# A change to a kernel

A Trainium2 kernel in Tile for eight cores. Each change is traced through the code before it is run; then its result is given, and at the end why.

## The inputs

From the reference program:

~~~python
kernel_name = 'mk_decoder_postln_d1_seqx_r4_3d5645'
~~~

The reference program's inputs, by name, type and shape, before any split over the cores:

~~~text
x: bfloat16 [8, 512, 256]
ctx_768: bfloat16 [8, 512, 192]
L0_attn_Wq: bfloat16 [256, 512]
L0_attn_Wk: bfloat16 [256, 512]
L0_attn_Wv: bfloat16 [256, 512]
L0_attn_Wo: bfloat16 [512, 256]
L0_attn_bo: bfloat16 [256]
L0_xattn_Wq: bfloat16 [256, 256]
L0_xattn_Wk: bfloat16 [192, 256]
L0_xattn_Wv: bfloat16 [192, 256]
L0_xattn_Wo: bfloat16 [256, 256]
L0_xattn_bo: bfloat16 [256]
L0_ffn_U1: bfloat16 [256, 64]
L0_ffn_V1: bfloat16 [64, 1024]
L0_ffn_b1: bfloat16 [1024]
L0_ffn_U2: bfloat16 [1024, 64]
L0_ffn_V2: bfloat16 [64, 256]
L0_ffn_b2: bfloat16 [256]
~~~

## The kernel

This version passes the check below.

~~~python
import concourse.bass as bass
import concourse.tile as tile
from concourse import mybir
from concourse.libnrt import PhysicalAddress, get_dma_mask_from_physical, logical_to_physical_core_id
from concourse.masks import make_identity
BF = mybir.dt.bfloat16
F32 = mybir.dt.float32
ACT = mybir.ActivationFunctionType
ALU = mybir.AluOpType
AX = mybir.AxisListType
ENG = mybir.EngineType
SYNC = mybir.DependencyInfo(mybir.DependencyClass.Sync, mybir.DependencyReason.DATA)
BODY = (ENG.PE, ENG.Activation, ENG.DVE, ENG.Pool, ENG.SP)
def input_shard_spec():
    b = ("core_a", "core_b", "hbm")
    return {"x": (b, None, None), "ctx_768": (b, None, None)}
def kernel(tc, ins, outs):
    nc = tc.nc
    out = outs[0]
    mm = nc.tensor.matmul
    with (
        tc.tile_pool(name="w", bufs=1) as wp,
        tc.tile_pool(name="s", bufs=2) as sp,
        tc.tile_pool(name="ps", bufs=1, space=bass.MemoryType.PSUM) as ps,
    ):
        def W(shape, name, dt=BF):
            return wp.tile(shape, dt, name=name)
        def S(shape, name, dt=BF, bufs=2):
            return sp.tile(shape, dt, name=name, bufs=bufs)
        five = ps.tile([128, 5, 512], F32, name="five")
        turn = [0]
        past, writer, reader = [], {}, {}
        tracked = [True]
        def touch(op, banks, write, also=()):
            if not tracked[0]:
                return
            ins = op.ins
            keep = [o for o, bs, w in past if (w or write) and not bs.isdisjoint(banks)] + [o.ins for o in also]
            for e in (ENG.PE, ENG.Activation, ENG.DVE):
                if e != ins.engine:
                    tc.declare_no_dep(ins, group=f"five {e}", keep=[o for o in keep if o.engine == e], reason="other bank")
            need = {}
            for b in banks:
                for o in (reader.get(b), None if write else writer.get(b)):
                    if o is not None:
                        need[o.name] = o
                if write:
                    writer[b] = ins
                    reader.pop(b, None)
                else:
                    reader[b] = ins
            for name in (n for n, o in need.items() if o.engine != ins.engine):
                tc.add_manual_dep(ins, name, SYNC, reason="same bank")
            tc.add_to_no_dep_group(f"five {ins.engine}", ins)
            past.append((ins, frozenset(banks), write))
        def big():
            turn[0] ^= 2
            return five[:, turn[0]:turn[0] + 2, :]
        def mid(shape, name, dt=F32):
            return ps.tile(shape, dt, name=name, tag="mid", bufs=3)
        ones = W([128, 128], "ones")
        nc.vector.memset(ones[:], 1.0)
        wide = ones[:].unsqueeze(1).to_broadcast([128, 4, 128])
        sel = W([128, 2], "sel")
        nc.vector.memset(sel[:], 0.0)
        nc.vector.memset(sel[0:64, 0:1], 1.0)
        nc.vector.memset(sel[64:128, 1:2], 1.0)
        zrow = W([1, 128], "zrow")
        nc.vector.memset(zrow[:], 0.0)
        ct = W([128, 4, 128], "ct")
        nc.vector.memset(ct[:], 0.0)
        pTs = [W([65, 128], f"pT{i}") for i in range(2)]
        qss = [W([65, 128], f"qs{i}") for i in range(4)]
        for b in pTs + qss:
            nc.vector.memset(b[64:65, :], 1.0)
        every = [W([128, 8, 256], f"every{t}") for t in range(4)]
        y3 = [W([128, 256], f"y3_{t}") for t in range(4)]
        xn = W([128, 4, 256], "xn")
        nc.sync.dma_start(out=xn[:], in_=ins["x"][0].rearrange("(t p) d -> p t d", p=128))
        def load(name, shape, rearr, eng, **kw):
            t = W(shape, name)
            eng.dma_start(out=t[:], in_=ins[name].rearrange(rearr, **kw))
            return t
        wk = load("L0_attn_Wk", [128, 2, 512], "(c p) h -> p c h", nc.sync, p=128)
        wv = load("L0_attn_Wv", [128, 2, 512], "(c p) h -> p c h", nc.sync, p=128)
        wq = load("L0_attn_Wq", [128, 2, 512], "(c p) h -> p c h", nc.sync, p=128)
        cn = W([128, 4, 192], "cn")
        nc.sync.dma_start(out=cn[:], in_=ins["ctx_768"][0].rearrange("(p t) d -> p t d", p=128))
        xwk = load("L0_xattn_Wk", [96, 2, 256], "(c p) h -> p c h", nc.sync, p=96)
        wo = load("L0_attn_Wo", [128, 4, 256], "(c p) h -> p c h", nc.sync, p=128)
        xwv = load("L0_xattn_Wv", [96, 2, 256], "(c p) h -> p c h", nc.sync, p=96)
        xwq = load("L0_xattn_Wq", [128, 2, 256], "(c p) h -> p c h", nc.sync, p=128)
        bo = W([128, 2, 256], "bo")
        nc.sync.dma_start(out=bo[:, 0, :], in_=ins["L0_attn_bo"][None, :].to_broadcast([128, 256]))
        nc.sync.dma_start(out=bo[:, 1, :], in_=ins["L0_xattn_bo"][None, :].to_broadcast([128, 256]))
        ident = W([128, 128], "ident")
        make_identity(nc, ident[:])
        ident = ident[:]
        mhalf = W([128, 1], "mhalf", F32)
        scr = W([128, 1], "scr", F32)
        nc.gpsimd.memset(mhalf[:], -0.5)
        nc.gpsimd.memset(scr[:], 1.0)
        nc.gpsimd.tensor_tensor(scr[:], scr[:], mhalf[:], ALU.pow)
        va = W([128, 4, 16, 17], "va")
        nc.gpsimd.memset(va[:], 1.0)
        u1 = W([128, 2, 128], "u1")
        nc.gpsimd.memset(u1[:], 0.0)
        u2 = W([128, 8, 128], "u2")
        nc.gpsimd.memset(u2[:], 0.0)
        xb = W([128, 4, 256], "xb", F32)
        nc.gpsimd.tensor_tensor(xb[:], xn[:], bo[:, 0:1, :].to_broadcast([128, 4, 256]), ALU.add)
        xwo = load("L0_xattn_Wo", [128, 2, 256], "(c p) h -> p c h", nc.gpsimd, p=128)
        nc.gpsimd.dma_start(out=u1[:, :, 0:64], in_=ins["L0_ffn_U1"].rearrange("(c p) h -> p c h", p=128))
        nc.gpsimd.dma_start(out=u2[:, :, 0:64], in_=ins["L0_ffn_U2"].rearrange("(c p) h -> p c h", p=128))
        v1 = W([65, 1024], "v1")
        nc.gpsimd.dma_start(out=v1[0:64, :], in_=ins["L0_ffn_V1"][:, :])
        nc.gpsimd.dma_start(out=v1[64:65, :], in_=ins["L0_ffn_b1"][None, :])
        v2 = W([65, 256], "v2")
        nc.gpsimd.dma_start(out=v2[0:64, :], in_=ins["L0_ffn_V2"][:, :])
        nc.gpsimd.dma_start(out=v2[64:65, :], in_=ins["L0_ffn_b2"][None, :])
        with tc.collective(replica_groups=[list(range(8))], shared_outs=[e[:] for e in every], sems=4) as cc:
            def send(t):
                for arm in tc.SwitchCoreId([ENG.Pool, ENG.SP], n=128):
                    rank = arm.logical % 8
                    root = logical_to_physical_core_id(arm.logical - rank)
                    pa = PhysicalAddress.from_phys(root)
                    mask = get_dma_mask_from_physical(arm.pa.phys, root)
                    cc.remote_dma(
                        every[t][:, rank, :], y3[t][:], remote_sem=cc.sems[t],
                        pid=pa.pnc, routing_id=pa.rid, dma_engine_mask=mask,
                    )
                    if rank == 0:
                        senders = [logical_to_physical_core_id(arm.logical + r) for r in range(8)]
                        total = sum(get_dma_mask_from_physical(p, root).bit_count() for p in senders)
                        cc.wait_inc(cc.sems[t], total, acquire=[every[t][:]])
                        nc.sync.dma_start(
                            out=out[:, t * 128:(t + 1) * 128, :].rearrange("r p d -> p r d"), in_=every[t][:]
                        )
            with tc.manual_schedule(engines={ENG.PE, ENG.Activation, ENG.DVE, ENG.Pool}):
                def idle(n):
                    for _ in range(n):
                        p = mid([128, 4, 128], "warm")
                        mm(p[:], ones[:], wide, start=True, stop=True)
                idle(6)
                masks = W([128, 8], "masks", F32)
                nc.vector.tensor_reduce(masks[:], ident.rearrange("p (h d) -> p h d", h=8), AX.X, ALU.add)
                maskb = W([128, 8], "maskb")
                nc.vector.tensor_copy(maskb[:], masks[:])
                xT = W([128, 2, 512], "xT")
                expk = W([128, 4, 512], "expk")
                eq = W([128, 4, 512], "eq")
                v = W([128, 4, 512], "v")
                for t in range(4):
                    p = mid([128, 2, 128], "xTp", BF)
                    for c in range(2):
                        nc.tensor.transpose(p[:, c, :], xn[:, t, c * 128:(c + 1) * 128], ident)
                    dst = xT[:, :, t * 128:(t + 1) * 128]
                    if t % 2:
                        nc.scalar.copy(dst, p[:])
                    else:
                        nc.vector.tensor_copy(dst, p[:])
                for t in range(4):
                    p = mid([128, 512], "kp")
                    for c in range(2):
                        mm(p[:], xT[:, c, t * 128:(t + 1) * 128], wk[:, c, :], start=c == 0, stop=c == 1)
                    nc.scalar.activation(expk[:, t, :], p[:], ACT.Exp)
                for tt in range(2):
                    p = big()
                    b0 = turn[0]
                    for i in range(2):
                        t = 2 * tt + i
                        for c in range(2):
                            touch(mm(p[:, i, :], xT[:, c, t * 128:(t + 1) * 128], wv[:, c, :], start=c == 0, stop=c == 1), {b0 + i}, True)
                    if tt:
                        touch(nc.vector.tensor_copy(v[:, 2:4, :], p), {b0, b0 + 1}, False)
                    else:
                        touch(nc.scalar.copy(v[:, 0:2, :], p), {b0, b0 + 1}, False)
                rk = W([128, 4], "rk", F32)
                def key_sums():
                    ksp = mid([128, 4], "ksp")
                    for j in range(4):
                        for t in range(4):
                            mm(ksp[:, j:j + 1], expk[:, t, j * 128:(j + 1) * 128], ones[:, 0:1], start=t == 0, stop=t == 3)
                    nc.vector.tensor_scalar(rk[:], ksp[:], 8.0, None, ALU.mult)
                    nc.vector.reciprocal(rk[:], rk[:])
                for j in range(4):
                    p = five[:, 4, :] if j == 3 else mid([128, 512], "qp")[:]
                    for c in range(2):
                        o = mm(p, wq[:, c, j * 128:(j + 1) * 128], xT[:, c, :], start=c == 0, stop=c == 1)
                        if j == 3:
                            touch(o, {4}, True)
                    o = nc.scalar.activation(eq[:, j, :], p, ACT.Exp)
                    if j == 3:
                        touch(o, {4}, False)
                key_sums()
                zr = W([128, 4, 8, 1], "zr")
                def contexts():
                    ctp = mid([128, 4, 128], "ctp")
                    for j in range(4):
                        for t in range(4):
                            sl = expk[:, t, j * 128:(j + 1) * 128]
                            mm(ctp[:, j, :], v[:, t, j * 128:(j + 1) * 128], sl, start=t == 0, stop=t == 3)
                    nc.vector.tensor_copy(ct[0:64, :, 0:64], ctp[0:64, :, 0:64])
                    nc.vector.tensor_copy(ct[64:128, :, 64:128], ctp[64:128, :, 64:128])
                def query_sums():
                    zp = mid([128, 4, 8], "zp")
                    for t in range(4):
                        for j in range(4):
                            mm(zp[:, t, 2 * j:2 * j + 2], eq[:, j, t * 128:(t + 1) * 128], sel[:], start=True, stop=True)
                    with nc.allow_low_precision("bf16 normaliser"):
                        nc.vector.reciprocal(zr[:, 0:2].rearrange("p t h o -> p t (h o)"), zp[:, 0:2])
                        nc.vector.reciprocal(zr[:, 2:4].rearrange("p t h o -> p t (h o)"), zp[:, 2:4])
                contexts()
                query_sums()
                qn = W([128, 4, 4, 128], "qn")
                def queries_mm(t):
                    p = mid([128, 4, 128], "rp")
                    for h in range(8):
                        half = slice(64 * (h % 2), 64 * (h % 2) + 64)
                        mm(p[half, h // 2, :], zr[:, t, h, :].to_broadcast([128, 64]), ident, start=True, stop=True)
                    return p
                def queries(t, p):
                    nc.vector.tensor_tensor(qn[:, t], eq[:, :, t * 128:(t + 1) * 128], p[:], ALU.mult)
                cT = W([96, 2, 512], "cT")
                kT = [W([128, 512], f"kT{c}") for c in range(2)]
                kz = [[W([128, 512], f"kz{g}_{c}") for c in range(2)] for g in range(8)]
                def keys():
                    p = big()
                    for c in range(2):
                        for d in range(2):
                            touch(mm(p[:, c, :], xwk[:, d, c * 128:(c + 1) * 128], cT[:, d, :], start=d == 0, stop=d == 1), {turn[0] + c}, True)
                    for c in range(2):
                        touch(nc.scalar.copy(kT[c][:], p[:, c, :]), {turn[0] + c}, False)
                def spread(pair, c):
                    for g in (2 * pair, 2 * pair + 1):
                        nc.vector.tensor_scalar(kz[g][c][:], kT[c][:], masks[:, g:g + 1], None, ALU.mult)
                def values_mm(t):
                    p = mid([128, 16, 16], "vxp")
                    for d in range(2):
                        mm(p[:].rearrange("p h d -> p (h d)"), cT[:, d, t * 128:(t + 1) * 128], xwv[:, d, :], start=d == 0, stop=d == 1)
                    nc.scalar.copy(va[:, t, :, 0:16], p[:])
                def stats(yp, banks=None):
                    st = S([128, 6], "st", F32, 3)
                    o = nc.vector.bn_stats(st[:], yp)
                    if banks:
                        touch(o, banks, False)
                    mv = S([128, 2], "mv", F32, 3)
                    nc.vector.bn_aggr(mv[:], st[:])
                    rs = S([128, 1], "rs", F32, 3)
                    ve = S([128, 1], "ve", F32, 3)
                    nc.vector.tensor_scalar(ve[:], mv[:, 1:2], 1e-5, None, ALU.add)
                    nc.gpsimd.tensor_tensor(rs[:], ve[:], mhalf[:], ALU.pow)
                    return mv, rs
                def norm(dst, yp, mv, rs, banks=None):
                    o = nc.vector.tensor_scalar(dst, yp, mv[:, 0:1], rs[:], ALU.subtract, ALU.mult)
                    if banks:
                        touch(o, banks, False)
                def transpose256(dst, src):
                    p = mid([128, 2, 128], "tp", BF)
                    for c in range(2):
                        nc.tensor.transpose(p[:, c, :], src[:, c * 128:(c + 1) * 128], ident)
                    nc.vector.tensor_copy(dst, p[:])
                x1T = W([128, 4, 2, 128], "x1T")
                qT = W([128, 2, 512], "qT")
                cws = [W([128, 256], f"cw{j}") for j in range(4)]
                scaled = []
                y1s, mvs, x1s, x1b = {}, {}, {}, {}
                def residual1():
                    yp = five[:, 4, 0:256]
                    touch(mm(yp, ones[0:1, :], bo[0:1, 0, :], start=True, stop=False), {4}, True)
                    for c in range(2):
                        touch(mm(yp[:, c * 128:(c + 1) * 128], xT[:, c, 0:128], ident, start=False, stop=False), {4}, True)
                    y1s[0] = yp
                def attend_mm(t):
                    if t:
                        y1s[t] = mid([128, 256], "yp")[:]
                    for j in range(4):
                        o = mm(y1s[t], qn[:, t, j, :], cws[j][:], start=t > 0 and j == 0, stop=j == 3)
                        if not t:
                            touch(o, {4}, True, scaled)
                def attend_sum(t):
                    if t:
                        yp = y1s[t]
                        y1s[t] = S([128, 256], "y1", F32, 4)[:]
                        nc.vector.tensor_tensor(y1s[t], yp, xb[:, t, :], ALU.add)
                    mvs[t] = stats(y1s[t], None if t else {4})
                def attend(t):
                    attend_mm(t)
                    attend_sum(t)
                def attend_norm(t):
                    x1s[t] = S([128, 256], "x1", BF, 4)
                    norm(x1s[t][:], y1s[t], *mvs[t], None if t else {4})
                    x1b[t] = S([128, 256], "x1b", F32, 4)
                    nc.gpsimd.tensor_tensor(x1b[t][:], x1s[t][:], bo[:, 1, :], ALU.add)
                def prefix(t):
                    transpose256(x1T[:, t], x1s[t][:])
                    yield 2
                    p = mid([128, 2, 128], "qTp")
                    for c in range(2):
                        for d in range(2):
                            mm(p[:, c, :], xwq[:, d, c * 128:(c + 1) * 128], x1T[:, t, d, :], start=d == 0, stop=d == 1)
                    nc.vector.tensor_copy(qT[:, :, t * 128:(t + 1) * 128], p[:])
                    yield 1
                ops = {}
                def score(i, b, shift=None):
                    t, s = divmod(i, 8)
                    c, pair = divmod(s, 4)
                    p = five[:, (2 * i + b) % 5, :]
                    if shift is not None:
                        rows = shift[:].unsqueeze(1).to_broadcast([16, 4, 128])
                        mm(p.rearrange("p (m n) -> p m n", m=4), pick[:, 2 * s + b, :], rows, start=True, stop=False)
                    for mc in range(4):
                        ms = slice(mc * 128, (mc + 1) * 128)
                        o = mm(p[:, ms], kz[2 * pair + b][c][:, ms], qT[:, c, t * 128:(t + 1) * 128], start=shift is None, stop=shift is None or mc == 3)
                        touch(o, {(2 * i + b) % 5}, True)
                def expo(i):
                    P = S([128, 2, 512], "P", BF, 4)
                    lo = min(2 * i % 5, (2 * i + 1) % 5)
                    src = five[:, 0:5:4, :] if 2 * i % 5 == 4 else five[:, lo:lo + 2, :]
                    touch(nc.scalar.activation(P[:], src, ACT.Exp, scale=0.25), {2 * i % 5, (2 * i + 1) % 5}, False)
                    return P
                def weigh(i, P):
                    t, s = divmod(i, 8)
                    if s == 0:
                        ops[t] = mid([128, 16, 17], "op")
                    for b in range(2):
                        h = 2 * s + b
                        k = 1 - b if 2 * i % 5 == 4 else b
                        for mc in range(4):
                            mm(ops[t][:, h, :], P[:, k, mc * 128:(mc + 1) * 128], va[:, mc, h, :], start=mc == 0, stop=mc == 3)
                hs = [W([128, 1024], f"h{t}", F32) for t in range(3)]
                gs = [W([128, 1024], f"g{t}") for t in range(4)]
                x2s = [W([128, 256], f"x2_{t}") for t in range(4)]
                x2Ts = [W([128, 2, 128], f"x2T{t}") for t in range(4)]
                q2s, y3s = {}, {}
                def weighted(t):
                    rec = S([128, 16, 1], "rec", F32)
                    nc.vector.reciprocal(rec[:], ops[t][:, :, 16:17])
                    on = S([128, 256], "on")
                    nc.vector.tensor_tensor(on[:].rearrange("p (h d) -> p h d", h=16), ops[t][:, :, 0:16], rec[:].to_broadcast([128, 16, 16]), ALU.mult)
                    return on
                def suffix(t):
                    on = weighted(t)
                    yield 2
                    oT = S([128, 2, 128], "oT")
                    transpose256(oT[:], on[:])
                    yield 1
                    yp = mid([128, 256], "y2p")
                    for c in range(2):
                        mm(yp[:], oT[:, c, :], xwo[:, c, :], start=c == 0, stop=c == 1)
                    y2 = S([128, 256], "y2", F32)
                    nc.vector.tensor_tensor(y2[:], yp[:], x1b[t][:], ALU.add)
                    st = stats(y2[:])
                    yield 4
                    norm(x2s[t][:], y2[:], *st)
                    yield 2
                    transpose256(x2Ts[t][:], x2s[t][:])
                    yield 2
                    pp = mid([128, 128], "pp")
                    for c in range(2):
                        mm(pp[:], u1[:, c, :], x2Ts[t][:, c, :], start=c == 0, stop=c == 1)
                    pT = pTs[t % 2]
                    nc.vector.tensor_copy(pT[0:64, :], pp[0:64, :])
                    yield 2
                    for half in range(2):
                        hp = mid([128, 512], "hp")
                        for f in range(4):
                            mm(hp[:, f * 128:(f + 1) * 128], v1[:, (4 * half + f) * 128:(4 * half + f + 1) * 128], pT[:], start=True, stop=True)
                        nc.vector.tensor_copy(hs[t][:, half * 512:(half + 1) * 512], hp[:])
                        yield 1
                def gate(t):
                    nc.scalar.activation(gs[t][:], hs[t][:], ACT.Gelu_apprx_tanh)
                def narrow_mm(t, fs):
                    for f in fs:
                        mm(q2s[t][:], u2[:, f, :], gs[t][:, f * 128:(f + 1) * 128], start=f == 0, stop=f == 7)
                def narrow(t):
                    q2s[t] = mid([128, 128], "fq")
                    narrow_mm(t, range(8))
                def residual3(t, yp):
                    o = [mm(yp, zrow[:], bo[0:1, 1, :], start=True, stop=False)]
                    for c in range(2):
                        o.append(mm(yp[:, c * 128:(c + 1) * 128], x2Ts[t][:, c, :], ident, start=False, stop=False))
                    if t < 3:
                        for k in o:
                            touch(k, {t}, True)
                    y3s[t] = yp
                def widen(t):
                    o = mm(y3s[t], qss[t][:], v2[:], start=False, stop=True)
                    if t < 3:
                        touch(o, {t}, True)
                def finish(t):
                    norm(y3[t][:], y3s[t], *mvs[t], {t} if t < 3 else None)
                chk = W([128, 128], "chk", F32)
                ok = W([128, 164], "ok")
                bad = W([1, 1], "bad", mybir.dt.int32)
                top = W([128, 36], "top")
                ksq = [W([128, 512], f"ksq{c}") for c in range(2)]
                def check_keys():
                    p = mid([128, 8, 8], "kk")
                    for c in range(2):
                        for m in range(4):
                            mm(p[:, 4 * c + m, :], ksq[c][:, m * 128:(m + 1) * 128], maskb[:], start=True, stop=True)
                    nc.vector.tensor_copy(chk[:, 0:64], p[:].rearrange("p a b -> p (a b)"))
                qsqs = [W([128, 2, 128], f"qsq{t}") for t in range(4)]
                def squares(src, dst):
                    for a, b in zip(src, dst):
                        nc.gpsimd.tensor_tensor(b[:], a[:], a[:], ALU.mult)
                def square_queries(t):
                    sl = qT[:, :, t * 128:(t + 1) * 128]
                    nc.gpsimd.tensor_tensor(qsqs[t][:], sl, sl, ALU.mult)
                def check_queries(ts):
                    p = mid([128, 3, 2, 8], "qq")
                    for k, t in enumerate(ts):
                        for c in range(2):
                            mm(p[:, k, c, :], qsqs[t][:, c, :], maskb[:], start=True, stop=True)
                    n = len(ts)
                    dst = chk[:, 64 + 16 * ts[0]:64 + 16 * (ts[0] + n)]
                    nc.vector.tensor_copy(dst, p[:, 0:n].rearrange("p k a b -> p (k a b)"))
                def check_sums():
                    for val, a, n in ((rk[:], 0, 4), (zr[:].rearrange("p t h o -> p (t h o)"), 4, 32)):
                        nc.gpsimd.tensor_scalar(top[:, a:a + n], val, 1e25, None, ALU.is_le)
                        nc.gpsimd.tensor_scalar(ok[:, a:a + n], val, 1e-30, None, ALU.is_ge)
                    nc.gpsimd.tensor_tensor(ok[:, 0:36], ok[:, 0:36], top[:], ALU.mult)
                def check_all():
                    nc.gpsimd.tensor_scalar(ok[:, 36:164], chk[:], 289.0, None, ALU.is_le)
                def verdict():
                    p = mid([1, 164], "cnt")
                    mm(p[:], ones[:, 0:1], ok[:], start=True, stop=True)
                    cnt = W([1, 1], "cnt", F32)
                    nc.vector.tensor_reduce(cnt[:], p[:], AX.X, ALU.add)
                    nc.vector.tensor_scalar(bad[:], cnt[:], 128 * 164 - 0.5, None, ALU.is_lt)
                pick = W([16, 16, 128], "pick")
                pick2 = W([8, 8, 64], "pick2")
                nkT = W([4, 128], "nkT")
                nkB = W([4, 4, 128], "nkB")
                nqT = W([8, 512], "nqT")
                def negT(dst, mx, n):
                    neg = S([128, 16], "neg")
                    nc.vector.tensor_scalar(neg[:, 0:n], mx, -1.0, None, ALU.mult)
                    p = mid([16, 128], "negp", BF)
                    nc.tensor.transpose(p[0:n, :], neg[:, 0:n], ident)
                    nc.vector.tensor_copy(dst, p[0:n, :])
                def shifted():
                    nc.vector.tensor_copy(pick[:], ident[0:16, 0:16].unsqueeze(2).to_broadcast([16, 16, 128]))
                    nc.vector.tensor_copy(pick2[:], ident[0:8, 0:8].unsqueeze(2).to_broadcast([8, 8, 64]))
                    kmx = S([128, 4], "kmx", F32)
                    for j in range(4):
                        p = mid([128, 512], "kp")
                        for c in range(2):
                            mm(p[:], wk[:, c, j * 128:(j + 1) * 128], xT[:, c, :], start=c == 0, stop=c == 1)
                        nc.vector.tensor_reduce(kmx[:, j:j + 1], p[:], AX.X, ALU.max)
                    negT(nkT[:], kmx[:], 4)
                    diag = ident[0:4, 0:4].unsqueeze(2).to_broadcast([4, 4, 128])
                    nc.vector.tensor_tensor(nkB[:], nkT[:].unsqueeze(1).to_broadcast([4, 4, 128]), diag, ALU.mult)
                    for t in range(4):
                        ts = slice(t * 128, (t + 1) * 128)
                        p = mid([128, 512], "kp")
                        mm(p[:], ones[0:4, :], nkB[:].rearrange("k j p -> k (j p)"), start=True, stop=False)
                        for c in range(2):
                            mm(p[:], xT[:, c, ts], wk[:, c, :], start=False, stop=c == 1)
                        nc.scalar.activation(expk[:, t, :], p[:], ACT.Exp)
                        p = mid([128, 512], "qp")
                        for c in range(2):
                            mm(p[:], xT[:, c, ts], wq[:, c, :], start=c == 0, stop=c == 1)
                        qmx = S([128, 8], "qmx", F32)
                        nc.vector.tensor_reduce(qmx[:], p[:].rearrange("p (h d) -> p h d", h=8), AX.X, ALU.max)
                        negT(nqT[:, ts], qmx[:], 8)
                    for j in range(4):
                        p = mid([128, 512], "qp")
                        mm(p[:], pick2[:, 2 * j:2 * j + 2, :].rearrange("p h d -> p (h d)"), nqT[:], start=True, stop=False)
                        for c in range(2):
                            mm(p[:], wq[:, c, j * 128:(j + 1) * 128], xT[:, c, :], start=False, stop=c == 1)
                        nc.scalar.activation(eq[:, j, :], p[:], ACT.Exp)
                    key_sums()
                    contexts()
                    query_sums()
                    for j in range(4):
                        p = mid([128, 256], "cwp")
                        mm(p[:], ct[:, j, :], wo[:, j, :], start=True, stop=True)
                        nc.vector.tensor_scalar(cws[j][:], p[:], rk[:, j:j + 1], None, ALU.mult)
                    residual1()
                    for t in range(4):
                        queries(t, queries_mm(t))
                        attend(t)
                        attend_norm(t)
                        for _ in prefix(t):
                            pass
                        smx = S([128, 16], "smx", F32)
                        for s in range(8):
                            c, pair = divmod(s, 4)
                            p = big()
                            for b in range(2):
                                mm(p[:, b, :], qT[:, c, t * 128:(t + 1) * 128], kz[2 * pair + b][c][:], start=True, stop=True)
                            nc.vector.tensor_reduce(smx[:, 2 * s:2 * s + 2], p, AX.X, ALU.max)
                        shift = S([16, 128], "shift")
                        negT(shift[:], smx[:], 16)
                        for i in range(8 * t, 8 * t + 8):
                            for b in range(2):
                                score(i, b, shift)
                            weigh(i, expo(i))
                        if t < 3:
                            for _ in suffix(t):
                                pass
                work = []
                clock = [0]
                def advance():
                    for item in reversed(list(work)):
                        if item[1] <= clock[0]:
                            n = next(item[0], None)
                            if n is None:
                                work.remove(item)
                            else:
                                item[1] = clock[0] + n
                    clock[0] += 1
                pt = mid([96, 2, 512], "cTp", BF)
                for c in range(2):
                    for t in range(4):
                        nc.tensor.transpose(pt[:, c, t * 128:(t + 1) * 128], cn[:, t, c * 96:(c + 1) * 96], ident)
                p = big()
                p3 = mid([128, 256], "cwp3")
                for j in range(4):
                    dst = p3[:] if j == 3 else p[:, j // 2, (j % 2) * 256:(j % 2 + 1) * 256]
                    o = mm(dst, ct[:, j, :], wo[:, j, :], start=True, stop=True)
                    if j < 3:
                        touch(o, {turn[0] + j // 2}, True)
                r0 = queries_mm(0)
                for j in range(3):
                    scaled.append(nc.scalar.mul(cws[j][:], p[:, j // 2, (j % 2) * 256:(j % 2 + 1) * 256], rk[:, j:j + 1]))
                    touch(scaled[-1], {turn[0] + j // 2}, False)
                nc.vector.tensor_scalar(cws[3][:], p3[:], rk[:, 3:4], None, ALU.mult)
                queries(0, r0)
                residual1()
                attend_mm(0)
                nc.vector.tensor_copy(cT[:], pt[:])
                keys()
                attend_sum(0)
                r1 = queries_mm(1)
                queries(1, r1)
                for t in range(2):
                    values_mm(t)
                attend_norm(0)
                squares(kT, ksq)
                spread(0, 0)
                attend_mm(1)
                pre = prefix(0)
                next(pre)
                values_mm(2)
                spread(1, 0)
                next(pre)
                values_mm(3)
                spread(2, 0)
                spread(3, 0)
                for i in range(2):
                    for b in range(2):
                        score(i, b)
                score(2, 0)
                flag = []
                steps = {
                    0: lambda: (spread(0, 1), attend_sum(1)),
                    1: lambda: spread(1, 1),
                    2: lambda: (spread(2, 1), attend_norm(1)),
                    3: lambda: (spread(3, 1), work.append([prefix(1), clock[0]])),
                    4: lambda: queries(2, queries_mm(2)),
                    5: lambda: attend(2),
                    6: lambda: check_keys(),
                    7: lambda: attend_norm(2),
                    8: lambda: work.append([prefix(2), clock[0]]),
                    10: lambda: (queries(3, queries_mm(3)), square_queries(0)),
                    11: lambda: square_queries(1),
                    12: lambda: attend(3),
                    13: lambda: square_queries(2),
                    14: lambda: check_sums(),
                    15: lambda: attend_norm(3),
                    17: lambda: check_queries([0, 1, 2]),
                    18: lambda: work.append([prefix(3), clock[0]]),
                    20: lambda: square_queries(3),
                    22: lambda: check_queries([3]),
                    23: lambda: check_all(),
                    25: lambda: verdict(),
                    27: lambda: flag.append(nc.values_load(bad[0:1, 0:1], engines=BODY, min_val=0, max_val=1)),
                }
                for i in range(32):
                    t, s = divmod(i, 8)
                    P = expo(i)
                    if i + 2 < 32:
                        score(i + 2, 1)
                    if i + 3 < 32:
                        score(i + 3, 0)
                    if i in steps:
                        steps[i]()
                    advance()
                    weigh(i, P)
                    if s == 7 and t < 3:
                        g = suffix(t)
                        work.append([g, clock[0] + next(g)])
                    advance()
                def tail(on):
                    for t in range(3):
                        gate(t)
                    y2p = mid([128, 256], "y2p")
                    mm(y2p[:], ones[0:1, :], bo[0:1, 1, :], start=True, stop=False)
                    for c in range(2):
                        mm(y2p[:, c * 128:(c + 1) * 128], x1T[:, 3, c, :], ident, start=False, stop=False)
                    idle(2)
                    oT = S([128, 2, 128], "oT")
                    transpose256(oT[:], on[:])
                    residual3(0, five[:, 0, 0:256])
                    for c in range(2):
                        mm(y2p[:], oT[:, c, :], xwo[:, c, :], start=False, stop=c == 1)
                    residual3(1, five[:, 1, 0:256])
                    st = stats(y2p[:])
                    narrow(0)
                    nc.vector.tensor_copy(qss[0][0:64, :], q2s[0][0:64, :])
                    norm(x2s[3][:], y2p[:], *st)
                    narrow(1)
                    widen(0)
                    nc.scalar.copy(qss[1][0:64, :], q2s[1][0:64, :])
                    idle(1)
                    narrow(2)
                    transpose256(x2Ts[3][:], x2s[3][:])
                    widen(1)
                    nc.scalar.copy(qss[2][0:64, :], q2s[2][0:64, :])
                    pp = mid([128, 128], "pp")
                    for c in range(2):
                        mm(pp[:], u1[:, c, :], x2Ts[3][:, c, :], start=c == 0, stop=c == 1)
                    nc.vector.tensor_copy(pTs[1][0:64, :], pp[0:64, :])
                    mvs[0] = stats(y3s[0], {0})
                    residual3(2, five[:, 2, 0:256])
                    for half in range(2):
                        hp = five[:, 3 + half, :]
                        for f in range(4):
                            touch(mm(hp[:, f * 128:(f + 1) * 128], v1[:, (4 * half + f) * 128:(4 * half + f + 1) * 128], pTs[1][:], start=True, stop=True), {3 + half}, True)
                        touch(nc.scalar.activation(gs[3][:, half * 512:(half + 1) * 512], hp, ACT.Gelu_apprx_tanh), {3 + half}, False)
                    mvs[1] = stats(y3s[1], {1})
                    finish(0)
                    send(0)
                    widen(2)
                    y3p = mid([128, 256], "y3p")
                    residual3(3, y3p[:])
                    q2s[3] = mid([128, 128], "fq")
                    narrow_mm(3, range(4))
                    idle(1)
                    mvs[2] = stats(y3s[2], {2})
                    finish(1)
                    send(1)
                    narrow_mm(3, range(4, 8))
                    nc.vector.tensor_copy(qss[3][0:64, :], q2s[3][0:64, :])
                    widen(3)
                    finish(2)
                    mvs[3] = stats(y3s[3])
                    send(2)
                    finish(3)
                    send(3)
                assert not work
                on = weighted(3)
                with tc.If(flag[0] == 1, preferred_fallthrough_block=False) as safe:
                    tracked[0] = False
                    shifted()
                    tail(weighted(3))
                    tracked[0] = True
                with safe.Else():
                    tail(on)
~~~

## The check

Each version is built for the chip and then run in the instruction-level simulator with its race detector on. The run must end, and the outputs must be finite and agree with the reference within bounds. A version can fail by a data race, a semaphore race, a deadlock, NaN or inf, wrong values, a read of memory that it has not written, or a refusal by the build. The simulator fills memory that was never written with NaN and refuses most reads of bytes that still belong to an earlier tile. Tile gives a tile its slot at its first write; tiles of one tag take their slots in the order in which the code first writes them, while other ready work may be reordered; a deadlock over slots is found when the kernel is built.

## Change 1, to the kernel above

~~~diff
--- before.py
+++ after.py
@@ -10,6 +10,7 @@
 AX = mybir.AxisListType
 ENG = mybir.EngineType
 SYNC = mybir.DependencyInfo(mybir.DependencyClass.Sync, mybir.DependencyReason.DATA)
+SPOT = (4, 2, 3)
 BODY = (ENG.PE, ENG.Activation, ENG.DVE, ENG.Pool, ENG.SP)
 def input_shard_spec():
     b = ("core_a", "core_b", "hbm")
@@ -69,7 +70,7 @@
         nc.vector.memset(zrow[:], 0.0)
         ct = W([128, 4, 128], "ct")
         nc.vector.memset(ct[:], 0.0)
-        pTs = [W([65, 128], f"pT{i}") for i in range(2)]
+        pTs = [W([65, 128], f"pT{i}") for i in range(4)]
         qss = [W([65, 128], f"qs{i}") for i in range(4)]
         for b in pTs + qss:
             nc.vector.memset(b[64:65, :], 1.0)
@@ -328,7 +329,6 @@
                         k = 1 - b if 2 * i % 5 == 4 else b
                         for mc in range(4):
                             mm(ops[t][:, h, :], P[:, k, mc * 128:(mc + 1) * 128], va[:, mc, h, :], start=mc == 0, stop=mc == 3)
-                hs = [W([128, 1024], f"h{t}", F32) for t in range(3)]
                 gs = [W([128, 1024], f"g{t}") for t in range(4)]
                 x2s = [W([128, 256], f"x2_{t}") for t in range(4)]
                 x2Ts = [W([128, 2, 128], f"x2T{t}") for t in range(4)]
@@ -341,10 +341,10 @@
                     return on
                 def suffix(t):
                     on = weighted(t)
-                    yield 2
+                    yield 3
                     oT = S([128, 2, 128], "oT")
                     transpose256(oT[:], on[:])
-                    yield 1
+                    yield 2
                     yp = mid([128, 256], "y2p")
                     for c in range(2):
                         mm(yp[:], oT[:, c, :], xwo[:, c, :], start=c == 0, stop=c == 1)
@@ -353,43 +353,52 @@
                     st = stats(y2[:])
                     yield 4
                     norm(x2s[t][:], y2[:], *st)
-                    yield 2
+                    yield 3
                     transpose256(x2Ts[t][:], x2s[t][:])
-                    yield 2
+                    yield 1
+                    lower(t)
+                def lower(t):
                     pp = mid([128, 128], "pp")
                     for c in range(2):
                         mm(pp[:], u1[:, c, :], x2Ts[t][:, c, :], start=c == 0, stop=c == 1)
-                    pT = pTs[t % 2]
-                    nc.vector.tensor_copy(pT[0:64, :], pp[0:64, :])
-                    yield 2
-                    for half in range(2):
-                        hp = mid([128, 512], "hp")
-                        for f in range(4):
-                            mm(hp[:, f * 128:(f + 1) * 128], v1[:, (4 * half + f) * 128:(4 * half + f + 1) * 128], pT[:], start=True, stop=True)
-                        nc.vector.tensor_copy(hs[t][:, half * 512:(half + 1) * 512], hp[:])
-                        yield 1
-                def gate(t):
-                    nc.scalar.activation(gs[t][:], hs[t][:], ACT.Gelu_apprx_tanh)
+                    nc.vector.tensor_copy(pTs[t][0:64, :], pp[0:64, :])
+                def gated_mm(t, b):
+                    for f in range(8):
+                        k = b + f // 4
+                        dst = five[:, k, (f % 4) * 128:(f % 4 + 1) * 128]
+                        touch(mm(dst, v1[:, f * 128:(f + 1) * 128], pTs[t][:], start=True, stop=True), {k}, True)
+                def gate(t, b, n=2):
+                    src = five[:, b:b + n, :]
+                    lo = (b % 2) * 512 if n == 1 else 0
+                    dst = gs[t][:, lo:lo + 512 * n].rearrange("p (k f) -> p k f", k=n)
+                    touch(nc.scalar.activation(dst, src, ACT.Gelu_apprx_tanh), set(range(b, b + n)), False)
+                def residual2(y2p):
+                    mm(y2p[:], ones[0:1, :], bo[0:1, 1, :], start=True, stop=False)
+                    for c in range(2):
+                        mm(y2p[:, c * 128:(c + 1) * 128], x1T[:, 3, c, :], ident, start=False, stop=False)
                 def narrow_mm(t, fs):
                     for f in fs:
                         mm(q2s[t][:], u2[:, f, :], gs[t][:, f * 128:(f + 1) * 128], start=f == 0, stop=f == 7)
                 def narrow(t):
                     q2s[t] = mid([128, 128], "fq")
                     narrow_mm(t, range(8))
-                def residual3(t, yp):
+                def residual3(t):
+                    yp = five[:, SPOT[t], 0:256] if t < 3 else mid([128, 256], "y3p")[:]
                     o = [mm(yp, zrow[:], bo[0:1, 1, :], start=True, stop=False)]
                     for c in range(2):
                         o.append(mm(yp[:, c * 128:(c + 1) * 128], x2Ts[t][:, c, :], ident, start=False, stop=False))
                     if t < 3:
                         for k in o:
-                            touch(k, {t}, True)
+                            touch(k, {SPOT[t]}, True)
                     y3s[t] = yp
                 def widen(t):
                     o = mm(y3s[t], qss[t][:], v2[:], start=False, stop=True)
                     if t < 3:
-                        touch(o, {t}, True)
+                        touch(o, {SPOT[t]}, True)
+                def last_stats(t):
+                    mvs[t] = stats(y3s[t], {SPOT[t]} if t < 3 else None)
                 def finish(t):
-                    norm(y3[t][:], y3s[t], *mvs[t], {t} if t < 3 else None)
+                    norm(y3[t][:], y3s[t], *mvs[t], {SPOT[t]} if t < 3 else None)
                 chk = W([128, 128], "chk", F32)
                 ok = W([128, 164], "ok")
                 bad = W([1, 1], "bad", mybir.dt.int32)
@@ -557,27 +566,24 @@
                 flag = []
                 steps = {
                     0: lambda: (spread(0, 1), attend_sum(1)),
-                    1: lambda: spread(1, 1),
-                    2: lambda: (spread(2, 1), attend_norm(1)),
-                    3: lambda: (spread(3, 1), work.append([prefix(1), clock[0]])),
-                    4: lambda: queries(2, queries_mm(2)),
-                    5: lambda: attend(2),
-                    6: lambda: check_keys(),
-                    7: lambda: attend_norm(2),
+                    1: lambda: (spread(1, 1), attend_norm(1)),
+                    2: lambda: (spread(2, 1), work.append([prefix(1), clock[0]])),
+                    3: lambda: (spread(3, 1), queries(2, queries_mm(2))),
+                    4: lambda: attend(2),
+                    6: lambda: (attend_norm(2), queries(3, queries_mm(3))),
+                    7: lambda: check_keys(),
                     8: lambda: work.append([prefix(2), clock[0]]),
-                    10: lambda: (queries(3, queries_mm(3)), square_queries(0)),
-                    11: lambda: square_queries(1),
-                    12: lambda: attend(3),
-                    13: lambda: square_queries(2),
-                    14: lambda: check_sums(),
-                    15: lambda: attend_norm(3),
+                    9: lambda: attend(3),
+                    12: lambda: attend_norm(3),
+                    13: lambda: (square_queries(0), square_queries(1)),
+                    14: lambda: square_queries(2),
+                    15: lambda: check_sums(),
+                    16: lambda: work.append([prefix(3), clock[0]]),
                     17: lambda: check_queries([0, 1, 2]),
-                    18: lambda: work.append([prefix(3), clock[0]]),
-                    20: lambda: square_queries(3),
-                    22: lambda: check_queries([3]),
-                    23: lambda: check_all(),
-                    25: lambda: verdict(),
-                    27: lambda: flag.append(nc.values_load(bad[0:1, 0:1], engines=BODY, min_val=0, max_val=1)),
+                    18: lambda: square_queries(3),
+                    21: lambda: (check_queries([3]), check_all()),
+                    23: lambda: verdict(),
+                    25: lambda: flag.append(nc.values_load(bad[0:1, 0:1], engines=BODY, min_val=0, max_val=1)),
                 }
                 for i in range(32):
                     t, s = divmod(i, 8)
@@ -588,66 +594,65 @@
                         score(i + 3, 0)
                     if i in steps:
                         steps[i]()
+                    if i == 31:
+                        gated_mm(0, 0)
+                        y2p = mid([128, 256], "y2p")
+                        residual2(y2p)
                     advance()
                     weigh(i, P)
                     if s == 7 and t < 3:
                         g = suffix(t)
                         work.append([g, clock[0] + next(g)])
                     advance()
-                def tail(on):
-                    for t in range(3):
-                        gate(t)
-                    y2p = mid([128, 256], "y2p")
-                    mm(y2p[:], ones[0:1, :], bo[0:1, 1, :], start=True, stop=False)
-                    for c in range(2):
-                        mm(y2p[:, c * 128:(c + 1) * 128], x1T[:, 3, c, :], ident, start=False, stop=False)
-                    idle(2)
+                def tail(on, y2p, redo):
+                    if redo:
+                        gated_mm(0, 0)
+                        residual2(y2p)
+                    gate(0, 0)
+                    gated_mm(1, 2)
+                    gate(1, 2)
                     oT = S([128, 2, 128], "oT")
                     transpose256(oT[:], on[:])
-                    residual3(0, five[:, 0, 0:256])
+                    residual3(0)
                     for c in range(2):
                         mm(y2p[:], oT[:, c, :], xwo[:, c, :], start=False, stop=c == 1)
-                    residual3(1, five[:, 1, 0:256])
                     st = stats(y2p[:])
+                    gated_mm(2, 0)
+                    gate(2, 0)
                     narrow(0)
                     nc.vector.tensor_copy(qss[0][0:64, :], q2s[0][0:64, :])
                     norm(x2s[3][:], y2p[:], *st)
                     narrow(1)
+                    nc.scalar.copy(qss[1][0:64, :], q2s[1][0:64, :])
                     widen(0)
-                    nc.scalar.copy(qss[1][0:64, :], q2s[1][0:64, :])
+                    residual3(1)
                     idle(1)
+                    transpose256(x2Ts[3][:], x2s[3][:])
                     narrow(2)
-                    transpose256(x2Ts[3][:], x2s[3][:])
+                    nc.scalar.copy(qss[2][0:64, :], q2s[2][0:64, :])
                     widen(1)
-                    nc.scalar.copy(qss[2][0:64, :], q2s[2][0:64, :])
-                    pp = mid([128, 128], "pp")
-                    for c in range(2):
-                        mm(pp[:], u1[:, c, :], x2Ts[3][:, c, :], start=c == 0, stop=c == 1)
-                    nc.vector.tensor_copy(pTs[1][0:64, :], pp[0:64, :])
-                    mvs[0] = stats(y3s[0], {0})
-                    residual3(2, five[:, 2, 0:256])
-                    for half in range(2):
-                        hp = five[:, 3 + half, :]
-                        for f in range(4):
-                            touch(mm(hp[:, f * 128:(f + 1) * 128], v1[:, (4 * half + f) * 128:(4 * half + f + 1) * 128], pTs[1][:], start=True, stop=True), {3 + half}, True)
-                        touch(nc.scalar.activation(gs[3][:, half * 512:(half + 1) * 512], hp, ACT.Gelu_apprx_tanh), {3 + half}, False)
-                    mvs[1] = stats(y3s[1], {1})
+                    lower(3)
+                    last_stats(0)
+                    residual3(2)
+                    gated_mm(3, 0)
+                    gate(3, 0, 1)
+                    gate(3, 1, 1)
+                    widen(2)
+                    last_stats(1)
                     finish(0)
                     send(0)
-                    widen(2)
-                    y3p = mid([128, 256], "y3p")
-                    residual3(3, y3p[:])
+                    residual3(3)
                     q2s[3] = mid([128, 128], "fq")
                     narrow_mm(3, range(4))
                     idle(1)
-                    mvs[2] = stats(y3s[2], {2})
+                    last_stats(2)
                     finish(1)
                     send(1)
                     narrow_mm(3, range(4, 8))
                     nc.vector.tensor_copy(qss[3][0:64, :], q2s[3][0:64, :])
                     widen(3)
                     finish(2)
-                    mvs[3] = stats(y3s[3])
+                    last_stats(3)
                     send(2)
                     finish(3)
                     send(3)
@@ -656,7 +661,7 @@
                 with tc.If(flag[0] == 1, preferred_fallthrough_block=False) as safe:
                     tracked[0] = False
                     shifted()
-                    tail(weighted(3))
+                    tail(weighted(3), y2p, True)
                     tracked[0] = True
                 with safe.Else():
-                    tail(on)
+                    tail(on, y2p, False)
~~~

### Trace

1. Hunks in diff order.
 - `SPOT = (4, 2, 3)`: new bank map for y3 of tiles 0 to 2.
 - `pTs` grows from two to four [65,128] tiles.
 - `hs` is dropped (three F32 [128,1024] SBUF tiles).
 - `suffix`: delays become 3, 2, 4, 3, 1, and the body ends in `lower(t)`.
 - `gated_mm`, `gate(t, b, n)`, `residual2`, `residual3(t)`, `last_stats`: gelu now reads `five` directly.
 - `steps`: attend and most prefix work moves earlier, and so do `check_queries([3])`, `check_all()`, `verdict()` and the flag load.
 - At `i == 31`: `gated_mm(0, 0)`, then `y2p = mid(...)` and `residual2(y2p)`, all before the `tc.If`.
 - `tail(on, y2p, redo)`: reordered; it takes the outer `y2p` in both branches.

2. Does every suffix end before `assert not work`? The clock is 2i at the first advance of trip i. At i=23, after that advance, the clock is 47, so suffix(2) is queued for 50. It runs at 50 (transpose), 52 (y2 and stats), 56 (norm), 59 (x2T) and 60 (`lower(2)`, generator ends). `next(item[0], None)` returns None and the item is removed at i=30. suffix(0) starts at 15 and suffix(1) at 31, so both end sooner. All pTs rows 0:64 for t=0..2 are written before use, and row 64 comes from `memset(b[64:65, :], 1.0)`.

3. Do moved steps read early?
 - prefix(1) is queued at i=2 and runs at clocks 4 and 6; qT tile 1 is written at i=3, before `score(8, 0)` at i=5.
 - prefix(2) runs at i=8 and 9, before `score(16, 0)` at i=13.
 - prefix(3) runs at 32 and 34 (i=16, 17), before `score(24, 0)` at i=21 and `square_queries(3)` at 18.
 - `attend_norm(1)` at 1 follows `attend_sum(1)` at 0; `attend_norm(2)` at 6 follows 4; `attend_norm(3)` at 12 follows 9.
 - chk is complete at 21 before `check_all()` in the same tuple; verdict at 23 and the flag at 25 follow.
 No early read.

4. Banks at i=31. Scores of i=30 use 60%5=0 and 61%5=1; i=31 uses 2 and 3; i=29 uses 3 and 4. `gated_mm(0, 0)` writes 0 and 1, last read by expo(30); `touch` finds `reader[0]` and `reader[1]` on Activation and adds a Sync dependency. Bank 0 and 1 are not read by expo(31).

5. Banks in the Else tail.
 - `gate(0, 0)` reads 0 and 1.
 - `gated_mm(1, 2)` writes 2 and 3 after expo(31).
 - `residual3(0)` writes 4, last read by expo(29).
 - `gated_mm(2, 0)` follows `gate(0, 0)`.
 - `residual3(1)` in 2 and `residual3(2)` in 3 follow `gate(1, 2)`.
 - `gated_mm(3, 0)` follows `gate(2, 0)`.
 - `gate(3, 0, 1)` and `gate(3, 1, 1)` give lo = 0 and 512, each on its own bank.
 Each cross-engine reuse is held by the `for o in (reader.get(b), ...)` loop. One reader per bank suffices: stats and norm are both on Vector.

6. Do start flags destroy an open sum? The Trainium skill's PSUM page says a first matmul clears the bits of a whole bank. Open groups are y3 in 4, 2 and 3 for tiles 0 to 2, and y2p, y3 of tile 3 and fq of tile 3, each in its own mid bank. While y3 for tile 0 is open in bank 4, gated matmuls use 0 to 3; with 2 and 3 open, only 0 and 1 are used. The four starts inside one gated bank are complete products in disjoint columns. On the chip, the redo in the If branch restarts y2p with `start=True`, so the earlier partial is overwritten.

7. Operands. `gs[t][:, lo:lo + 512 * n].rearrange("p (k f) -> p k f", k=n)` matches `five[:, b:b + n, :]` at [128,n,512]. SBUF shrinks overall, since `hs` held 12 KiB per partition.

8. Small tags. `mv`, `rs` and `st` have three slots. In the tail the y2 statistics are consumed by `norm(x2s[3]...)` before `last_stats(0)`, after which at most two are open. Enough.

9. Mid slots in the main loop: `bufs=3`. At i=31 `ops[3]` holds one, y2p takes another, and `on = weighted(3)` then frees `ops[3]`. No block there.

10. Question: what is the lifetime of y2p now? Formerly `y2p = mid(...)` stood inside `tail`, so each branch had its own tile, whose last reader was that branch's `norm(x2s[3][:], y2p[:], *st)`. Now one tile is first written before the If and accessed in both branches. Tile's release of a tile depends on all its accessors, and these include the matmuls, stats and norm traced under `safe.Else()`. So while the If branch is scheduled, the release cannot have happened, and two mid slots remain for all of it.

11. Does `shifted()` live on two? ksp, ctp, zp, kp, negp and cwp follow one another. In attend, `rp` is read by the Vector multiply before `yp` is needed. In the score loop only `ops[t]` is open, and `weighted(t)` ends it; suffix tiles then go one or two at a time. For t=3 `ops[3]` lasts until `tail(weighted(3), y2p, True)`. Two suffice.

12. Does the tail live on two? The oT transpose, fq0, fq1, the first warm tile, the x2T transpose, fq2 and pp are each consumed by a copy that needs no later tile. Then, in order:
 - `residual3(3)` first writes `mid([128, 256], "y3p")`, open until `finish(3)`.
 - `q2s[3] = mid([128, 128], "fq")` is first written by `narrow_mm(3, range(4))`, open until the copy into `qss[3]`.
 - `idle(1)` first writes a `warm` tile.
 That is y2p, y3p, fq3 and warm: four tiles for three slots.

13. Can one be freed for warm? fq3's copy reads after `narrow_mm(3, range(4, 8))`, which stands behind the warm matmul on TensorE, and `manual_schedule` includes `ENG.PE`, so the written order holds. y3p needs `widen(3)`, which needs that copy. y2p's release needs Else accessors that come after this branch. Each candidate waits on something behind warm. In the former code y2p was released after `norm(x2s[3]...)`, so y3p, fq3 and warm fitted exactly.

14. Limit of the finding: if the builder could free an outer tile separately inside each branch after its last use there, slot three would return and the tail would fit. No printed line shows that; a release depending on all accessors speaks against it. The Else branch might free y2p after its norm, but the If branch is built as well.

15. Weighing: bank order, accumulation groups and the moved steps close, the riskiest of them being `gated_mm(0, 0)` at i=31, closed by the Sync dependency on expo(30). The remaining fault is y2p held across the branches while `idle(1)` asks for a fourth mid slot. The forecast is a slot deadlock at build, with the branch-release rule as the remaining doubt.

Verdict before the run: it deadlocks (chance of passing: 33 in 100).

### Result

The version deadlocked.

~~~text
concourse.bass_interp.DeadlockException: Deadlock detected!
Tile warm_2827 (needed by I-2828, InstMatmult from kernel.py::144) is waiting for a slot of tag 'mid' of pool 'ps' (bufs=3); all of that tag's slots are held by fq_2822, y2p_1320, y3p_2818.
If the tiles on a line above must be live at the same time, raise bufs= for their tag or give some of them another tag.
Core 0, ins I-2999, InstMatmult from kernel.py::381 deadlocked waiting for instruction I-2828, InstMatmult from kernel.py::144 to start in instruction I-2999
Core 0, ins I-3000, InstMatmult from kernel.py::381 deadlocked waiting for instruction I-2999, InstMatmult from kernel.py::381 to start in instruction I-3000
Core 0, ins I-3001, InstMatmult from kernel.py::381 deadlocked waiting for instruction I-3000, InstMatmult from kernel.py::381 to start in instruction I-3001
Core 0, ins I-3003, InstTensorCopy from kernel.py::652 deadlocked waiting for instruction I-3002, InstMatmult from kernel.py::381 to complete in instruction I-3003
Core 0, ins I-3004, InstMatmult from kernel.py::395 deadlocked waiting for instruction I-3003, InstTensorCopy from kernel.py::652 to complete in instruction I-3004
Core 0, ins I-3004, InstMatmult from kernel.py::395 deadlocked waiting for instruction I-3002, InstMatmult from kernel.py::381 to start in instruction I-3004
Core 0, ins I-3005, InstTensorScalarPtr from kernel.py::256 deadlocked waiting for instruction I-3003, InstTensorCopy from kernel.py::652 to start in instruction I-3005
Core 0, ins I-3007, InstBNStats from kernel.py::245 deadlocked waiting for instruction I-3004, InstMatmult from kernel.py::395 to complete in instruction I-3007
Core 0, ins I-3007, InstBNStats from kernel.py::245 deadlocked waiting for instruction I-3005, InstTen
~~~

## Trying a fix

Steps 10 to 13 found this: y2p_1320 spans both branches, y3p_2818 waits for widen(3), and fq_2822 waits for the matmuls behind I-2828, so warm_2827 has no slot. residual3(3) can restart inside y2p, whose readers are then done, keeping the early partial and bufs=3.

~~~diff
--- before.py
+++ after.py
@@ -383,6 +383,6 @@
                     q2s[t] = mid([128, 128], "fq")
                     narrow_mm(t, range(8))
-                def residual3(t):
-                    yp = five[:, SPOT[t], 0:256] if t < 3 else mid([128, 256], "y3p")[:]
+                def residual3(t, last=None):
+                    yp = five[:, SPOT[t], 0:256] if t < 3 else last
                     o = [mm(yp, zrow[:], bo[0:1, 1, :], start=True, stop=False)]
                     for c in range(2):
@@ -642,5 +642,5 @@
                     finish(0)
                     send(0)
-                    residual3(3)
+                    residual3(3, y2p[:])
                     q2s[3] = mid([128, 128], "fq")
                     narrow_mm(3, range(4))
~~~

Only y2p, fq3 and warm are now open at idle(1): three mid tiles for three slots. The start=True matmul in residual3(3) comes after the x2T transpose, which needs norm(x2s[3]), the last reader of the old y2p sum. Both shapes are 128 by 256. The new risk is reuse of a tile across branches; a bank or semaphore fault in the Else tail, hidden so far, weighs more. Chance of passing: 85 in 100.

The patched version passed the check.

The run confirms that three slots suffice for both tails and that no hidden fault in the Else tail stopped the check; the patched version was not run on a chip. The patch cures the fault: the last y3 sum follows the y2 sum in one tile, after its readers. It gives up `y3p`'s separate bank and keeps the early `gated_mm(0, 0)` and `residual2(y2p)`.

## Why change 1 failed

The deciding rule is that a tile's release depends on all its accessors, so a tile shared by an If and its Else holds its slot through the If branch. Before the change, y2p was allocated inside `tail` and released after that branch's `norm(x2s[3][:], y2p[:], *st)`, which left all three slots for the end of the tail. That the blocked tail is the If branch's is likely; the message does not name the branch.

On a chip. The build stops while the instructions are being ordered, so no program exists and nothing reaches a chip.

The trace in hindsight. The forecast was right. Steps 10, 12 and 13 decided it. Step 12 is false in one detail: it has the first warm tile consumed by a copy, but nothing reads a warm tile, so its slot waits only on its own matmul, and the count of four stands. Step 6's "gated matmuls use 0 to 3" is too wide: between `residual3(0)` and `widen(0)` stands only `gated_mm(2, 0)`, in banks 0 and 1, so its conclusion holds. Step 14 left open a release inside each branch; the result settles that y2p was still held when warm asked.

To carry over. When a pool tile's first write moves ahead of an If/Else whose Else branch still uses it, count its slot as held through the first branch, and recount that tag's live tiles at the branch's fullest point.
